# A change to a kernel

A Trainium2 kernel in raw Bass. Each change is traced through the code before it is run; then its result is given, and at the end why.

## The inputs

From the reference program:

~~~python
kernel_name = 'mk_metaformer_d2_conv_nhwc768_r4_f30307'
~~~

The reference program's inputs, by name, type and shape:

~~~text
x: float32 [4, 32, 32, 192]
L0_conv_qkv_w: float32 [576, 192]
L0_conv_qkv_b: float32 [576]
L0_conv_proj_w: float32 [192, 192]
L0_conv_proj_b: float32 [192]
L0_conv_rel_pos_h: float32 [63, 16]
L0_conv_rel_pos_w: float32 [63, 16]
L0_ffn_gate_w: float32 [8, 192]
L0_ffn_gate_bank: float32 [8, 192, 384]
L0_ffn_up_bank: float32 [8, 192, 384]
L0_ffn_down_bank: float32 [8, 384, 192]
L1_conv_qkv_w: float32 [576, 192]
L1_conv_qkv_b: float32 [576]
L1_conv_proj_w: float32 [192, 192]
L1_conv_proj_b: float32 [192]
L1_conv_rel_pos_h: float32 [63, 16]
L1_conv_rel_pos_w: float32 [63, 16]
L1_ffn_ln1_g: float32 [192]
L1_ffn_ln1_b: float32 [192]
L1_ffn_in_w: float32 [576, 192]
L1_ffn_in_b: float32 [576]
L1_ffn_out_w: float32 [192, 192]
L1_ffn_out_b: float32 [192]
L1_ffn_mlp_w1: float32 [192, 768]
L1_ffn_mlp_b1: float32 [768]
L1_ffn_mlp_w2: float32 [768, 192]
L1_ffn_mlp_b2: float32 [192]
L1_ffn_ln2_g: float32 [192]
L1_ffn_ln2_b: float32 [192]
L1_ffn_gate_w: float32 [4, 192]
L1_ffn_gate_b: float32 [4]
L1_ffn_exp_w1: float32 [4, 192, 768]
L1_ffn_exp_b1: float32 [4, 768]
L1_ffn_exp_w2: float32 [4, 768, 192]
L1_ffn_exp_b2: float32 [4, 192]
~~~

## The kernel

This version passes the check below. Parts that the changes do not touch are left out, as marked.

~~~python
from contextlib import ExitStack
import numpy as np
import concourse.bass as bass
from concourse import mybir
F32 = mybir.dt.float32
F16 = mybir.dt.float16
U32 = mybir.dt.uint32
ALU = mybir.AluOpType
ACT = mybir.ActivationFunctionType
AX = mybir.AxisListType
B, SIDE, C, NH, HD = 4, 32, 192, 12, 16
L = SIDE * SIDE
T = B * L
P = 128
TILES = T // P
CHUNK = 512
C0, C1 = P, C - P
GROUPS = 3
GH = NH // GROUPS
GW = GH * HD
KT = L // P
# ... lines 22 to 29 stand in the diff
R_LOW = 97
R_END = R_LOW + HD
QUARTERS = 4
def ts(i, n):
    return bass.ts(i, n)
class Pool:
    def __init__(self, nc, name):
        self.nc, self.name, self.stack, self.sems = nc, name, ExitStack(), []
    def __enter__(self):
        return self
    def __exit__(self, *what):
        if what[0] is None:
            nc, sems = self.nc, self.sems
            with nc.Block() as block:
                @block.sync
                def _(sp):
                    for s in sems:
                        sp.sem_clear(s)
        self.stack.close()
    def sb(self, name, width, dt=F32, parts=P):
        return self.stack.enter_context(self.nc.sbuf_tensor(f"{self.name}_{name}", [parts, width], dt))
    def ps(self, name, width=CHUNK):
        return self.stack.enter_context(self.nc.psum_tensor(f"{self.name}_{name}", [P, width], F32))
    def sem(self, name):
        s = self.stack.enter_context(self.nc.semaphore(f"{self.name}_{name}"))
        self.sems.append(s)
        return s
def linker(engine, sem):
    count = [0]
# ... lines 59 to 63 left out
def layer_norm(nc, name, src, eps, stats, turned_to, ident, gain=None, shift=None, parts=None, inner=None, direct=False):
    with Pool(nc, name) as m:
        mean, mdiff, vsum, var, std, rstd = (m.sb(n, TILES) for n in ("mean", "mdiff", "vsum", "var", "std", "rstd"))
        s_stats, s_chain, s_std = m.sem("stats"), m.sem("chain"), m.sem("std")
        s_norm, s_turned, s_evac = m.sem("norm"), m.sem("turned"), m.sem("evac")
        s_stored = m.sem("stored")
# ... lines 70 to 79 left out
                def moments(turn):
                    link(dve.tensor_tensor(mean[:, :], half[:, 1, :], half[:, 4, :], ALU.add))
                    link(dve.tensor_tensor(mdiff[:, :], half[:, 1, :], half[:, 4, :], ALU.subtract))
                    link(dve.tensor_tensor(vsum[:, :], half[:, 2, :], half[:, 5, :], ALU.add))
                    link(dve.tensor_tensor(mdiff[:, :], mdiff[:, :], mdiff[:, :], ALU.mult))
                    link(dve.tensor_scalar(vsum[:, :], vsum[:, :], 1.0 / C, eps, ALU.mult, ALU.add))
                    link(dve.scalar_tensor_tensor(out=var[:, :], in0=mdiff[:, :], scalar=0.25, in1=vsum[:, :],
                                                  op0=ALU.mult, op1=ALU.add))
                    link(dve.tensor_scalar(mean[:, :], mean[:, :], 0.5, None, ALU.mult))
                    dve.wait_ge(s_std, turn + 1)
                    link(dve.reciprocal(rstd[:, :], std[:, :]))
                    link(dve.tensor_tensor(std[:, :], rstd[:, :], rstd[:, :], ALU.mult))
                    link(dve.tensor_tensor(std[:, :], std[:, :], var[:, :], ALU.mult))
                    link(dve.tensor_scalar(std[:, :], std[:, :], -0.5, 1.5, ALU.mult, ALU.add))
                    link(dve.tensor_tensor(rstd[:, :], rstd[:, :], std[:, :], ALU.mult))
# ... lines 95 to 201 left out
def qkv(nc, name, parts, vt, w, scratch):
    rel = "rel_h" in w
# ... lines 204 to 207 left out
    with Pool(nc, name) as m:
# ... lines 209 to 211 left out
        bqk, bias, bv = m.sb("bqk", GROUPS), m.sb("bias", GROUPS), m.sb("bv", C)
        scale, gain = m.sb("scale", 1), m.sb("gain", 1)
# ... lines 214 to 218 left out
        s_w, s_b, s_tab, s_init, s_tabs = m.sem("w"), m.sem("b"), m.sem("tab"), m.sem("init"), m.sem("tabs")
        s_wh, s_wl, s_bias = m.sem("wh"), m.sem("wl"), m.sem("bias")
        s_qk, s_qt, s_hi, s_lo, s_st = m.sem("qk"), m.sem("qt"), m.sem("hi"), m.sem("lo"), m.sem("st")
        s_v, s_vt = m.sem("v"), m.sem("vt")
        s_rel, s_rhi, s_rlo = m.sem("rel"), m.sem("rhi"), m.sem("rlo")
# ... lines 224 to 235 left out
        with nc.Block() as block:
# ... lines 237 to 277 left out
            def _(pool):
                pool.memset(scale[0:GW, :], float(HD) ** -0.5).then_inc(s_init, 1)
                pool.memset(scale[GW:P, :], 1.0).then_inc(s_init, 1)
# ... lines 281 to 377 left out
            def _(act):
# ... lines 379 to 382 left out
                for c in range(CHUNKS):
                    for g in range(GROUPS):
# ... lines 385 to 390 left out
                        for buf, rows in ((queries, slice(0, GW)), (keys, slice(GW, P))):
                            act.activation(buf[rows, at(c, g)], qp[n % 2][rows, :], ACT.Identity,
                                           bias=bias[rows, g:g + 1], scale=gain[rows, 0:1]).then_inc(s_hi, 1)
# ... lines 394 to 400 left out
                for g in range(GROUPS):
                    for k in range(2):
                        if g:
                            act.wait_ge(s_rst[k], g * 256)
                        for qq in range(8):
                            n = g * 16 + 8 * k + qq
                            act.wait_ge(s_rel, n + 1)
                            src, out, _ = rel_views(rp[qq % 4], rhi[k], rhi[k], k, qq)
                            act.activation(out, src, ACT.Identity).then_inc(s_rhi, 1)
# ... lines 410 to 413 left out
def row_bank(bank, k, j):
    if k == 0:
        return bank[:, :].rearrange("p (b s j x) -> p j b s x", b=B, s=2, j=4)[:, j]
    return bank[:, j * P:(j + 1) * P].rearrange("p (n y) -> p n y", y=QSIDE)
def rel_views(bank, part, high, k, qq):
    half, first = qq // 4, qq % 4 * 4
    if k == 0:
        src = bank[:, :].rearrange("p (b s m) -> p b s m", b=B, s=2)
        where = [t[:, :].rearrange("p (b u s m) -> p u b s m", b=B, u=2, s=2)[
            :, half, :, :, first * QSIDE:(first + 4) * QSIDE] for t in (part, high)]
    else:
        src = bank[:, :].rearrange("p (j n y) -> p n y j", j=4, y=QSIDE)
# ... lines 426 to 432 stand in the diff
        ka = [m.sb(f"ka{u}", 2 * L, F16) for u in range(RING)]
        halves = 2 if rel else 1
        RANK = 64 if rel else HD
        qm = [m.sb(f"qm{u}", halves * L, F16) for u in range(RING)]
        km = [m.sb(f"km{u}", L, F16) for u in range(RING)]
        vs = [m.sb(f"vs{u}", 2 * KT * 32) for u in range(RING)]
        osb = [m.sb(f"o{u}", CHUNK) for u in range(RING)]
        pr = [[m.sb(f"p{h}{k}", L) for k in range(2)] for h in range(2)]
# ... lines 441 to 448 stand in the diff
        s_ones = m.sem("ones")
        s_ld = [m.sem(f"ld{u}") for u in range(RING)]
        s_lm = [m.sem(f"lm{u}") for u in range(RING)]
        s_vs, s_mm, s_mx = m.sem("vs"), m.sem("maxprod"), m.sem("maxima")
        s_chain = m.sem("chain")
        s_m16, s_row, s_qm = m.sem("m16"), m.sem("maxrow"), m.sem("qamax")
        s_s, s_e, s_pv = m.sem("scores"), m.sem("exp"), m.sem("pv")
        s_o, s_at = m.sem("out"), [m.sem(f"maxplaced{k}") for k in range(2)]
        s_st = [m.sem(f"st{u}") for u in range(RING)]
# ... lines 458 to 462 left out
        def queries(h, version, first, count):
            at = (h * versions + version) * L + first
            return slice(at, at + count)
        def load(sp, pair, u):
            heads = bass.ds(pair * 2, 2)
            for part, row in ((0, R_QK), (1, R_QK + HD), (0, R_LOW)):
                sp.dma_start(ka[u][row:row + HD, :].rearrange("p (h n) -> p h n", h=2),
                             scratch["qk"][1, heads, part, :, :].rearrange("h r n -> r h n")).then_inc(s_ld[u], 16)
            if not rel:
                for part, row in ((0, R_QK), (0, R_QK + HD), (1, R_LOW)):
                    sp.dma_start(qa[u][row:row + HD, :].rearrange("p (h n) -> p h n", h=2),
                                 scratch["qk"][0, heads, part, :, :].rearrange("h r n -> r h n")
                                 ).then_inc(s_ld[u], 16)
                return
            for h in range(2):
# ... lines 478 to 483 left out
                for k in range(2):
                    for half in range(2):
                        row = R_REL + 2 * QSIDE * k
# ... lines 487 to 489 left out
                        sp.dma_start(dst, src.broadcast_to([2 * QSIDE, 2, L])).then_inc(s_ld[u], 16)
        def load_maxima(sp, pair, u):
            for h in range(2):
                head = bass.ds(pair * 2 + h, 1)
                base = 64 * h
                sp.dma_start(km[u][base:base + HD, :],
                             scratch["qk"][1, head, 0, :, :].rearrange("a r n -> (a r) n")).then_inc(s_lm[u], 16)
                src = scratch["qk"][0, head, 0, :, :].rearrange("a r n -> (a r) n").unsqueeze(1)
                sp.dma_start(qm[u][base:base + HD, :].rearrange("p (v n) -> p v n", v=halves),
                             src.broadcast_to([HD, halves, L])).then_inc(s_lm[u], 16)
# ... lines 500 to 504 left out
                for half in range(2):
                    row = base + (2 + half) * HD
                    src = scratch["rel"][head, 1, half, 0].rearrange("a r n -> (a r) n").unsqueeze(1)
                    sp.dma_start(qm[u][row:row + QSIDE, :].rearrange("p (v n) -> p v n", v=halves),
                                 src.broadcast_to([QSIDE, halves, L])).then_inc(s_lm[u], 16)
        def place_rows(sp, pair, u):
            sp.wait_ge(s_qm, pair + 1)
            for v in range(versions):
                for h in range(2):
# ... lines 514 to 526 stand in the diff
        def free(item, pair):
            if item[1] == "row":
                return s_qm, pair + (item[0] + 1)
            return s_mx, (pair + item[0]) * MAXES + (item[1] + 1)
        def use_bank(pe, pair, pos, item, u, skip=()):
            started = pair is None
            g = pos if started else len(START) + len(USES) * u + pos
            if item[1] == "row":
# ... lines 535 to 545 left out
            bank, q = mps[g % 3], 0 if started else pair
            v = (u + item[0]) % RING
            if item[1] == "row":
                pe.wait_ge(s_m16, q + (item[0] + 1))
                ins = pe.matmul(bank[0:2 * KT, 0:P], m16[:, :], ident16, start=True, stop=True)
                ins.then_inc(s_row, 1)
            else:
                n = item[1]
                h, qi, c = n % 2, n // 4, n // 2 % 2
                rows = slice(64 * h, 64 * h + RANK)
                q0 = (c if rel else 0) * L + qi * P
                ins = pe.matmul(bank[:, :], qm[v][rows, q0:q0 + P], km[v][rows, c * CHUNK:(c + 1) * CHUNK],
                                start=True, stop=True)
                ins.then_inc(s_mm, 1)
        def score(pe, pair, u, h, kt, first=False):
            if kt == 0:
                pe.wait_ge(s_at[0], (pair + 1) * 32)
            if not first:
                pe.wait_ge(s_e, pair * 16 + (2 * kt + h - 1))
            version = kt * P // Q if rel else 0
            if rel and kt == Q // P:
                pe.wait_ge(s_at[1], (pair + 1) * (32 * (versions - 1)))
            kcol = slice(h * L + kt * P, h * L + (kt + 1) * P)
            for c in range(2):
                ins = pe.matmul(sps[h][:, c * CHUNK:(c + 1) * CHUNK], ka[u][0:R_END, kcol],
                                qa[u][0:R_END, queries(h, version, c * CHUNK, CHUNK)], start=True, stop=True)
            ins.then_inc(s_s, 1)
        def weigh(pe, pair, u, kt):
            pe.wait_ge(s_e, pair * 16 + (2 * kt + 2))
            if kt == 0:
                pe.wait_ge(s_vs, pair * 2 + 2)
                pe.wait_ge(s_o, pair + 1)
            for h in range(2):
                for c in range(2):
                    row = 32 * (2 * h + c)
                    ins = pe.matmul(ops[row:row + 32, :], vs[u][:, (h * KT + kt) * 32:(h * KT + kt + 1) * 32],
                                    pr[h][kt % 2][:, c * CHUNK:(c + 1) * CHUNK], start=kt == 0, stop=kt == KT - 1)
            ins.then_inc(s_pv, 1)
        def pe_pair(pe, turn, pair, u, skip=()):
            pos = 0
            def maxima(steps):
                nonlocal pos
                for item in steps:
                    if item[0] not in skip:
                        if item == (2, 0):
# ... lines 591 to 613 stand in the diff
            dve.wait_ge(s_mm, pair * MAXES + (n + 1))
            dve.tensor_reduce(mx[:, n:n + 1], bank[:, :], AX.X, ALU.max).then_inc(s_mx, 1)
            if n < MAXES - 1:
                return
            dve.wait_ge(s_mx, pair * MAXES + MAXES)
# ... lines 619 to 622 left out
            dve.tensor_scalar(m16[:, :], m32[:, :], -1.0, None, ALU.mult).then_inc(s_m16, 1)
        def act_row(act, pair, u, bank):
            act.wait_ge(s_row, pair + 1)
            act.activation(mrow[u][:, :], bank[0:2 * KT, 0:P], ACT.Copy).then_inc(s_qm, 1)
        def dve_pair(dve, pair, u, skip=()):
            for item in USES:
                if item[0] not in skip and item[1] != "row":
                    dve_max(dve, pair + item[0], item[1], bank_of(u, item))
        def stage_values(pool, pair, u):
            src = vt[:, ts(pair, KT * 2 * HD)].rearrange("p (k f) -> p k f", k=KT)
# ... lines 633 to 643 stand in the diff
                    load_maxima(sp, u, u)
                    for h in range(2 if rel else 0):
                        sp.dma_start(ka[u][R_REL:R_QK, h * L:(h + 1) * L], hot).then_inc(s_ld[u], 16)
                    load(sp, u, u)
                def refill(it, u, last):
# ... lines 649 to 654 left out
                load_maxima(sp, RING, 0)
                place_rows(sp, 1, 1)
                with sp.Fori(1, LAST) as it:
                    for u in range(RING):
                        refill(it, u, False)
# ... lines 660 to 679 stand in the diff
                pe.wait_ge(s_lm[0], 16 * MAX_LOADS + CONST)
                for pos, item in enumerate(START):
                    if item == (1, 0):
                        pe.wait_ge(s_lm[1], 16 * MAX_LOADS + CONST)
                    use_bank(pe, None, pos, item, 0)
                pe.wait_ge(s_ld[0], 16 * LOADS + CONST)
                score(pe, 0, 0, 0, 0, first=True)
                score(pe, 0, 0, 1, 0, first=True)
                with pe.Fori(0, LAST) as it:
                    for u in range(RING):
# ... lines 690 to 695 stand in the diff
                    ones = vs[u][:, :].rearrange("p (k f) -> p k f", f=32)
                    dve.memset(ones[:, :, HD:32], 1.0).then_inc(s_ones, 1)
                    dve.memset(ka[u][R_MAX:R_MAX + 1, :], 1.0).then_inc(s_ones, 1)
                    if not rel:
                        for buf in (qa, ka):
                            dve.memset(buf[u][R_REL:R_QK, :], 0.0).then_inc(s_ones, 1)
# ... lines 702 to 717 stand in the diff
                    act.wait_ge(s_s, pair * 16 + (2 * kt + h + 1))
                    if kt >= 2:
                        act.wait_ge(s_pv, pair * KT + (kt - 1))
                    act.activation(pr[h][kt % 2][:, :], sps[h][:, :], ACT.Exp).then_inc(s_e, 1)
                def sums(turn, pair, u):
                    act.wait_ge(s_pv, pair * KT + KT)
                    act.wait_ge(s_st[u], (turn + 1) * 16)
                    act.activation(osb[u][:, :], ops[:, :], ACT.Copy).then_inc(s_o, 1)
                def store(pair, u):
                    act.wait_ge(s_o, pair + 2)
# ... lines 728 to 744 stand in the diff
                with act.Fori(1, LAST) as it:
                    for u in range(RING):
                        act_pair(it, it * RING + u, u)
                for u in range(RING):
# ... lines 749 to 843 stand in the diff
        self.xt, self.w, self.experts, self.bias, self.b2 = xt, w, experts, bias, b2
        self.iota = iota.unsqueeze(1).broadcast_to([P, 4, E8])
        self.gw = [m.sb("gw0", 32), m.sb("gw1", 32, parts=C1)]
        self.gb = m.sb("gb", experts) if bias is not None else None
        self.b2s = m.sb("b2", experts * C) if b2 is not None else None
        self.logits, self.value, self.comb, self.scaled = (
            m.sb(n, TILES * E8) for n in ("logits", "value", "comb", "scaled"))
        self.one = m.sb("one", TILES)
# ... lines 852 to 855 left out
        self.s_gw, self.s_pad, self.s_begin = m.sem("gw"), m.sem("gwpad"), m.sem("begin")
        self.s_l, self.s_copy, self.s_turned = m.sem("logit"), m.sem("lcopy"), m.sem("lturned")
        self.s_read, self.s_exp, self.s_chain = m.sem("gread"), m.sem("gexp"), m.sem("gchain")
        self.loads = 2 + (bias is not None) + (b2 is not None)
        self.count = (4 if bias is None else 2) + 10 + 5 + (3 if bias is None else 2) + 2
# ... lines 861 to 916 left out
    def exp(self, act):
        act.wait_ge(self.s_begin, 2 + (self.experts < E8))
        act.activation(self.value[:, :], self.value[:, :], ACT.Exp).then_inc(self.s_exp, 1)
    def steps(self, dve, chunk, res):
        done = [0]
# ... lines 922 to 977 left out
W_SCALE = 64.0
def feed_forward(nc, name, parts, room, res, blocks, mt, w_up, w_down, ident, gate_bank=None, b_up=None, gate=None,
                 b_down=None, stats=None, final=None):
# ... lines 981 to 1009 left out
        s_down, s_y, s_bias = m.sem("down"), m.sem("y"), m.sem("bias")
# ... lines 1011 to 1052 left out
            def _(pool):
                if gates:
                    gates.clear(pool)
# ... lines 1056 to 1251 left out
def turn(nc, name, src, parts, ident):
    xa_hi, xa_lo, xb = parts
    with Pool(nc, name) as m:
# ... lines 1255 to 1257 left out
        with nc.Block() as block:
            @block.tensor
            def _(pe):
                for n in range(TILES // 4):
                    if n >= 2:
                        pe.wait_ge(s_lo, 2 * n - 2)
                    for j in range(4):
                        t = 4 * n + j
                        pe.transpose(t0[n % 2][:, j * P:(j + 1) * P], src[:, t * C:t * C + C0], ident)
                        ins = pe.transpose(t1[n % 2][0:C1, j * P:(j + 1) * P], src[:, t * C + C0:(t + 1) * C], ident)
                    ins.then_inc(s_t, 1)
            @block.scalar
            def _(act):
                for n in range(TILES // 4):
                    act.wait_ge(s_t, n + 1)
                    cols = slice(n * CHUNK, (n + 1) * CHUNK)
                    act.activation(xa_hi[:, cols], t0[n % 2][:, :], ACT.Identity).then_inc(s_hi, 1)
                    act.activation(xb[0:C1, cols], t1[n % 2][0:C1, :], ACT.Identity).then_inc(s_hi, 1)
            @block.vector
            def _(dve):
                for n in range(TILES // 4):
                    cols = slice(n * CHUNK, (n + 1) * CHUNK)
                    dve.wait_ge(s_hi, 2 * n + 2)
                    dve.tensor_tensor(xa_lo[:, cols], t0[n % 2][:, :], xa_hi[:, cols], ALU.subtract).then_inc(s_lo, 1)
                    dve.tensor_tensor(xb[C1:P, cols], t1[n % 2][0:C1, :], xb[0:C1, cols],
                                      ALU.subtract).then_inc(s_lo, 1)
def build(nc, a, out, stop=99):
    with ExitStack() as ctx:
        def sb(name, width, dt=F32, parts=P):
            return ctx.enter_context(nc.sbuf_tensor(name, [parts, width], dt))
        x = sb("x", TILES * C)
        y = sb("y", TILES * C)
        vt = sb("vt", TILES * C)
        xt = [sb("xt0", T), sb("xt1", T)]
        ident, ident16 = sb("ident", P), sb("ident16", P, F16)
        iota, cols = sb("iota", 8), sb("cols", 8)
        stats = sb("stats", TILES * 6)
        scratch = {
            "qk": nc.dram_tensor("qk_parts", [2, B * NH, 2, HD, L], F16, kind="Internal").ap(),
            "rel": nc.dram_tensor("rel_parts", [B * NH, 2, 2, 2, QSIDE, L], F16, kind="Internal").ap(),
# ... lines 1298 to 1303 stand in the diff
            with nc.Block() as block:
                @block.vector
                def _(dve):
                    for n in range(4):
                        dve.wait_ge(s_x[n], 16)
                        for t in range(8 * n, 8 * n + 8):
                            dve.bn_stats(stats[:, ts(t, 6)], x[:, ts(t, C)]).then_inc(s_bn, 1)
                @block.sync
                def _(sp):
                    for n in range(4):
                        sp.dma_start(x[:, n * 8 * C:(n + 1) * 8 * C].rearrange("p (t f) -> p t f", t=8),
                                     a["x"][n * 8 * P:(n + 1) * 8 * P, :].rearrange("(t p) f -> p t f", p=P)
                                     ).then_inc(s_x[n], 16)
                    sp.dma_start(ident[:, :], a["ident"]).then_inc(s_in, 16)
                    sp.dma_start(ident16[:, :], a["ident16"]).then_inc(s_in, 16)
                    sp.dma_start(iota[:, :], a["iota"].broadcast_to([P, 8])).then_inc(s_in, 16)
                    for k, key in enumerate(("ln1_g", "ln1_b", "ln2_g", "ln2_b")):
                        sp.dma_start(cols[:, 2 * k:2 * k + 1], a[key][0:C0, :]).then_inc(s_in, 16)
                        sp.dma_start(cols[0:C1, 2 * k + 1:2 * k + 2], a[key][C0:C, :]).then_inc(s_in, 16)
                    sp.wait_ge(s_in, 11 * 16)
        idn = ident[:, :]
        def thirds(tile):
            wide = tile[:, :].bitcast(F16)
            return [wide[:, T * k:T * (k + 1)] for k in range(3)]
        parts = thirds(vt)
        hidden = [t[:, :].bitcast(F16) for t in xt]
        room = [t[:, 0:T].bitcast(F16) for t in (xt[0], xt[1], y)]
        stages = []
        def conv(l):
            w = {k: a[f"{l}_{k}"] for k in ("wqk", "bqk", "wv", "bv", "rel_h", "rel_w")}
# ... lines 1334 to 1342 stand in the diff
                                           gate=dict(xt=xt, w=a["f0_gate"], experts=8, iota=iota[:, :]),
                                           stats=stats))
        conv("c1")
        w1 = {k: a[f"f1_{k}"] for k in ("wqk", "bqk", "wv", "bv")}
        def hidden_qkv():
            with nc.sbuf_tensor("f1_parts", [P, TILES * C], F32) as wide:
                layer_norm(nc, "h", y, 1e-5, stats, xt, idn, gain=cols[:, 0:2], shift=cols[:, 2:4],
# ... lines 1350 to 1357 stand in the diff
                                         parts=parts))
        stages.append(lambda: feed_forward(nc, "moe", parts, hidden, y, 4, 6, a["exp_w1"], a["exp_w2"], idn, b_up=a["exp_b1"],
                                           gate=dict(xt=xt, w=a["f1_gate"], experts=4, iota=iota[:, :], bias=a["f1_gate_b"],
                                                     b2=a["exp_b2"]), final=(x, out)))
        for s in stages[:stop]:
            s()
def _attn(inputs, l, qkv_w, qkv_b, proj_w, proj_b):
    w, bias = np.asarray(inputs[qkv_w]), np.asarray(inputs[qkv_b])
    q, k, v = w[0:C], w[C:2 * C], w[2 * C:]
    bq, bk = bias[0:C], bias[C:2 * C]
    groups = [slice(GW * g, GW * (g + 1)) for g in range(GROUPS)]
# ... lines 1369 to 1404 left out
    row, column = (np.equal.outer(np.arange(QSIDE), t) for t in (token % Q // QSIDE, token % QSIDE))
# ... lines 1406 to 1421 left out
~~~

## The check

Each version is built for the chip and then run in the instruction-level simulator with its race detector on. The run must end, and the outputs must be finite and agree with the reference within bounds. A version can fail by a data race, a semaphore race, a deadlock, NaN or inf, wrong values, a read of memory that it has not written, or a refusal by the build. The simulator fills memory that was never written with NaN and refuses most reads of bytes that still belong to an earlier tile.

## Change 1, to the kernel above

~~~diff
--- before.py
+++ after.py
@@ -22,8 +22,8 @@
 QSIDE = SIDE // 2
 Q = QSIDE * QSIDE
 PAIRS = B * NH // 2
-EARLY_HEADS = (B - 1) * NH
 RING = 3
+HALF, HALVES = C // 2, 2 * B
 R_REL = 0
 R_QK = 64
 R_MAX = 96
@@ -426,7 +426,8 @@
         where = [t[:, :].rearrange("p (n s y x) -> p s n y x", s=2, y=QSIDE, x=QSIDE)[
             :, half, :, :, first:first + 4] for t in (part, high)]
     return src, where[0], where[1]
-def attention(nc, name, vt, rel, scratch, hot, ident16, room=None, spots=None):
+def attention(nc, name, vt, rel, scratch, hot, ident16, by_pool, res, wo, bo, stats=None, room=None, spots=None, spare=None,
+              ctx=None):
     with Pool(nc, name) as m:
         versions = QUARTERS if rel else 1
         qa = room or [m.sb(f"qa{u}", 2 * L, F16) for u in range(RING)]
@@ -441,8 +442,22 @@
         mx = m.sb("mx", 2 * KT * 2)
         m32, m16 = m.sb("m32", 2 * KT), m.sb("m16", 2 * KT, F16)
         mrow = [m.sb(f"mrow{u}", P, F16, parts=2 * KT) for u in range(RING)]
-        z, rz = m.sb("z", CHUNK), m.sb("rz", CHUNK)
-        s_z, s_rz, s_rzst = m.sem("z"), m.sem("rz"), m.sem("rzst")
+        z, rz = m.sb("z", 64, parts=HALF), m.sb("rz", 64, parts=HALF)
+        num, inv = ([spare[0:HALF, k * L:(k + 1) * L] for k in range(2)] if spare is not None else
+                    [m.sb(f"t{k}", L, parts=HALF)[:, :] for k in range(2)])
+        xh, xl = ctx or [m.sb(f"x{k}", HALVES * L, F16, parts=HALF)[:, :] for k in range(2)]
+        pw = m.sb("pw", 2 * C, parts=HALF)
+        pwh, pwl = (m.sb(n, 2 * C, F16, parts=HALF) for n in ("pwh", "pwl"))
+        bias = m.sb("bias", C)
+        s_rz = m.sem("rz")
+        by_sync = {k: m.sem(f"{k}sync") for k in by_pool}
+        m.sems += by_pool.values()
+        s_mul, s_xh, s_x = m.sem("mul"), m.sem("xh"), m.sem("x")
+        s_mul7, s_xh7, s_x7 = ([m.sem(f"{n}{c}") for c in range(2)] for n in ("mullast", "xhlast", "xlast"))
+        s_pw, s_pwh, s_pwl, s_bias = m.sem("pw"), m.sem("pwh"), m.sem("pwl"), m.sem("bias")
+        s_y, s_add, s_bn = m.sem("y"), m.sem("add"), m.sem("bn")
+        heads = scratch["o"].rearrange("a (h c r) n -> (a h) c r n", h=2, c=2)
+        zheads = scratch["rz"].rearrange("(h c) n -> h (c n)", c=2)
         sps = [m.ps(f"s{h}", L) for h in range(2)]
         mps = [m.ps(f"m{k}") for k in range(3)]
         ops = m.ps("o")
@@ -514,13 +529,12 @@
                     sp.dma_start(qa[u][R_MAX:R_MAX + 1, queries(h, v, 0, L)],
                                  mrow[u][h * KT:(h + 1) * KT, :]).then_inc(s_at[v > 0], 16)
         EARLY = 14
-        counts = [(2, 0, 0, 0)] + (KT - 2) * [(0, 2, 2, 0)] + [(0, 2, 2, 2)]
         ROWS = 5
         items, PLAN = [(1, n) for n in range(EARLY, MAXES)] + [(2, n) for n in range(EARLY)], []
-        for kt in range(KT):
-            PLAN.append([[items.pop(0) for _ in range(c)] for c in counts[kt]])
-            if kt == ROWS:
-                PLAN[kt][2] += [(1, "row")]
+        for step in range(1, KT + 1):
+            PLAN.append([[items.pop(0) for _ in range(2)] for _ in range(2)])
+            if step == ROWS:
+                PLAN[-1][1] += [(1, "row")]
         assert not items
         USES = [item for steps in PLAN for step in steps for item in step]
         START = [(0, n) for n in range(MAXES)] + [(0, "row")] + [(1, n) for n in range(EARLY)]
@@ -591,23 +605,17 @@
                             pe.wait_ge(s_lm[(u + 2) % RING], (turn + (u + 2) // RING + 1) * (16 * MAX_LOADS) + CONST)
                         use_bank(pe, pair, pos, item, u, skip)
                     pos += 1
-            for kt in range(KT):
-                if kt:
-                    score(pe, pair, u, 0, kt)
-                maxima(PLAN[kt][0])
-                if kt:
-                    score(pe, pair, u, 1, kt)
-                maxima(PLAN[kt][1])
-                if kt:
-                    weigh(pe, pair, u, kt - 1)
-                if kt == KT - 1 and 1 not in skip:
+            for step in range(1, KT + 1):
+                if step < KT:
+                    for h in range(2):
+                        score(pe, pair, u, h, step)
+                elif 1 not in skip:
                     pe.wait_ge(s_ld[(u + 1) % RING], (turn + (u + 1) // RING + 1) * (16 * LOADS) + CONST)
-                    score(pe, pair + 1, (u + 1) % RING, 0, 0)
-                maxima(PLAN[kt][2])
-            weigh(pe, pair, u, KT - 1)
-            if 1 not in skip:
-                score(pe, pair + 1, (u + 1) % RING, 1, 0)
-            maxima(PLAN[KT - 1][3])
+                    for h in range(2):
+                        score(pe, pair + 1, (u + 1) % RING, h, 0)
+                maxima(PLAN[step - 1][0])
+                weigh(pe, pair, u, step - 1)
+                maxima(PLAN[step - 1][1])
         def bank_of(u, item):
             return mps[(len(START) + len(USES) * u + USES.index(item)) % 3]
         def dve_max(dve, pair, n, bank):
@@ -633,11 +641,78 @@
             for h in range(2):
                 dst = vs[u][:, h * KT * 32:(h + 1) * KT * 32].rearrange("p (k f) -> p k f", k=KT)
                 pool.tensor_copy(dst[:, :, 0:HD], src[:, :, h * HD:(h + 1) * HD]).then_inc(s_vs, 1)
+        def sums_of(i):
+            return row_sums(scratch)[bass.ds(i * (4 * RING), 4 * RING), :].rearrange("r (q n) -> r q n", n=64)
+        def load_sums(queue, i, s):
+            queue.dma_start(z[:, :], sums_of(i)).then_inc(s["z"], 16)
+            for c in range(2):
+                queue.dma_start(num[:, c * CHUNK:(c + 1) * CHUNK], heads[bass.ds(i * (2 * RING), 2 * RING), c, 0:HD, :]
+                                ).then_inc(s["numinv"], 16)
+        def load_inverses(queue, i, done, s, stored):
+            queue.wait_ge(s_rz, done)
+            queue.dma_start(scratch["rz"][bass.ds(i * (4 * RING), 4 * RING), :].rearrange("r (q n) -> r q n", n=64),
+                            rz[:, :]).then_inc(s["rzst"], 16)
+            queue.wait_ge(s["rzst"], stored * 16)
+            queue.dma_start(inv, zheads[bass.ds(i * (2 * RING), 2 * RING), :].unsqueeze(1).broadcast_to(
+                [2 * RING, HD, L])).then_inc(s["numinv"], 16)
+        def invert(dve, s, done):
+            dve.wait_ge(s["z"], done * 16)
+            dve.reciprocal(rz[:, :], z[:, :]).then_inc(s_rz, 1)
+        def project(pe):
+            pe.wait_ge(s_pwl, 1)
+            pe.wait_ge(s_e, PAIRS * 16)
+            for i in range(TILES // 2):
+                b = i // (KT // 2)
+                if i % (KT // 2) == 0 and b < B - 1:
+                    pe.wait_ge(s_x, 2 * b + 2)
+                elif b == B - 1 and i % 2 == 0:
+                    pe.wait_ge(s_x, HALVES - 1)
+                    pe.wait_ge(s_x7[i % (KT // 2) // 2], 1)
+                if i >= 4:
+                    pe.wait_ge(s_add, i - 3)
+                bank = yp[i % 4]
+                for t in range(2 * i, 2 * i + 2):
+                    out = bank[:, t % 2 * C:(t % 2 + 1) * C]
+                    for j in range(2):
+                        at = slice((2 * b + j) * L + t % KT * P, (2 * b + j) * L + (t % KT + 1) * P)
+                        w = slice(j * C, (j + 1) * C)
+                        pe.matmul(out, xh[:, at], pwh[:, w], start=j == 0, stop=False)
+                        pe.matmul(out, xh[:, at], pwl[:, w], start=False, stop=False)
+                        ins = pe.matmul(out, xl[:, at], pwh[:, w], start=False, stop=j == 1)
+                ins.then_inc(s_y, 1)
+        def add(dve, i):
+            dve.wait_ge(s_y, i + 1)
+            if i % 2 == 0:
+                dve.wait_ge(s_bias, i // 2 + 1)
+            cols = slice(2 * i * C, 2 * (i + 1) * C)
+            dve.scalar_tensor_tensor(out=res[:, cols], in0=yp[i % 4][:, 0:2 * C], scalar=1.0 / W_SCALE,
+                                     in1=res[:, cols], op0=ALU.mult, op1=ALU.add).then_inc(s_add, 1)
+            if i:
+                moments(dve, i - 1)
+        def moments(dve, i):
+            if stats is None:
+                return
+            dve.wait_ge(s_add, i + 1)
+            for t in range(2 * i, 2 * i + 2):
+                dve.bn_stats(stats[:, ts(t, 6)], res[:, ts(t, C)]).then_inc(s_bn, 1)
+        def scale_last(engine, c):
+            cols = slice(c * CHUNK, (c + 1) * CHUNK)
+            engine.wait_ge(by_sync["numinv"], 48)
+            engine.tensor_tensor(num[:, cols], num[:, cols], inv[:, cols], ALU.mult).then_inc(s_mul7[c], 1)
+        def low_last(engine, c):
+            cols, at = slice(c * CHUNK, (c + 1) * CHUNK), slice((HALVES - 1) * L + c * CHUNK,
+                                                                (HALVES - 1) * L + (c + 1) * CHUNK)
+            engine.wait_ge(s_xh7[c], 1)
+            engine.tensor_tensor(xl[:, at], num[:, cols], xh[:, at], ALU.subtract).then_inc(s_x7[c], 1)
+        yp = [sps[k // 2][:, k % 2 * CHUNK:(k % 2 + 1) * CHUNK] for k in range(4)]
         LAST = PAIRS // RING - 1
         LATE = [()] * (RING - 2) + [(2,), (1, 2)]
         with nc.Block() as block:
             @block.sync
             def _(sp):
+                for j in range(2):
+                    sp.dma_start(pw[:, j * C:(j + 1) * C], wo[j * HALF:(j + 1) * HALF, :]).then_inc(s_pw, 16)
+                sp.dma_start(bias[:, :], bo.broadcast_to([P, C])).then_inc(s_pw, 16)
                 for u in range(RING):
                     for h in range(2 if rel else 0):
                         sp.dma_start(km[u][64 * h + HD:64 * h + 64, :], spots).then_inc(s_lm[u], 16)
@@ -660,20 +735,37 @@
                 for u in range(RING):
                     refill(LAST, u, u == RING - 1)
                 place_rows(sp, PAIRS - 1, RING - 1)
+                sp.wait_ge(s_x, HALVES - 1)
                 for u in range(RING):
-                    sp.wait_ge(s_st[u], 16 * (EARLY_HEADS // 2 // RING + 1))
-                sp.dma_start(z[0:2 * EARLY_HEADS, :], row_sums(scratch)[0:2 * EARLY_HEADS, :]).then_inc(s_z, 16)
-                sp.wait_ge(s_rz, 1)
-                sp.dma_start(scratch["rz"][0:2 * EARLY_HEADS, :], rz[0:2 * EARLY_HEADS, :]).then_inc(s_rzst, 16)
-                sp.wait_ge(s_rzst, 16)
+                    sp.wait_ge(s_st[u], 16 * (PAIRS // RING + 1))
+                load_sums(sp, HALVES - 1, by_sync)
+                load_inverses(sp, HALVES - 1, HALVES, by_sync, 1)
             @block.gpsimd
             def _(pool):
                 for u in range(RING):
                     stage_values(pool, u, u)
+                pool.wait_ge(s_pw, 3 * 16)
+                for n in range(TILES // 4):
+                    tiles = res[:, 4 * n * C:4 * (n + 1) * C].rearrange("p (t f) -> p t f", t=4)
+                    pool.tensor_tensor(tiles, tiles, bias[:, :].unsqueeze(1).broadcast_to([P, 4, C]),
+                                       ALU.add).then_inc(s_bias, 1)
                 with pool.Fori(1, PAIRS // RING) as it:
                     for u in range(RING):
                         pool.wait_ge(s_pv, it * (KT * RING) + KT * (u + 1 - RING))
                         stage_values(pool, it * RING + u, u)
+                    for u in range(RING):
+                        pool.wait_ge(s_st[u], it * 16 + 16)
+                    load_sums(pool, it - 1, by_pool)
+                    load_inverses(pool, it - 1, it, by_pool, it)
+                    pool.wait_ge(by_pool["numinv"], it * 48)
+                    pool.tensor_tensor(num, num, inv, ALU.mult).then_inc(s_mul, 1)
+                    pool.wait_ge(s_mul, it)
+                    pool.tensor_copy(xh[:, ts(it - 1, L)], num).then_inc(s_xh, 1)
+                    pool.wait_ge(s_xh, it)
+                    pool.tensor_tensor(xl[:, ts(it - 1, L)], num, xh[:, ts(it - 1, L)], ALU.subtract).then_inc(s_x, 1)
+                    pool.wait_ge(s_x, it)
+                scale_last(pool, 1)
+                low_last(pool, 1)
             @block.tensor
             def _(pe):
                 pe.wait_ge(s_ones, ONES)
@@ -690,6 +782,7 @@
                         pe_pair(pe, it, it * RING + u, u)
                 for u in range(RING):
                     pe_pair(pe, LAST, LAST * RING + u, u, LATE[u])
+                project(pe)
             @block.vector
             def _(dve):
                 for u in range(RING):
@@ -702,16 +795,32 @@
                 for u in range(RING):
                     dve.sem_inc(s_st[u], 16)
                 dve.sem_inc(s_o, 1)
+                dve.wait_ge(s_pwh, 1)
+                dve.scalar_tensor_tensor(out=pwl[:, :], in0=pw[:, :], scalar=W_SCALE, in1=pwh[:, :],
+                                         op0=ALU.mult, op1=ALU.subtract).then_inc(s_pwl, 1)
                 for pos, item in enumerate(START):
                     if item[1] != "row":
                         dve_max(dve, item[0], item[1], mps[pos % 3])
-                with dve.Fori(0, LAST) as it:
+                for u in range(RING):
+                    dve_pair(dve, u, u)
+                with dve.Fori(1, LAST) as it:
                     for u in range(RING):
+                        if u == 1:
+                            invert(dve, by_pool, it)
                         dve_pair(dve, it * RING + u, u)
                 for u in range(RING):
+                    if u == 1:
+                        invert(dve, by_pool, LAST)
                     dve_pair(dve, LAST * RING + u, u, LATE[u])
-                dve.wait_ge(s_z, 16)
-                dve.reciprocal(rz[0:2 * EARLY_HEADS, :], z[0:2 * EARLY_HEADS, :]).then_inc(s_rz, 1)
+                for i in range(TILES // 2):
+                    if i == 4:
+                        invert(dve, by_sync, 1)
+                    if i == 8:
+                        scale_last(dve, 0)
+                        low_last(dve, 0)
+                    add(dve, i)
+                moments(dve, TILES // 2 - 1)
+                dve.wait_ge(s_add, TILES // 2)
             @block.scalar
             def _(act):
                 def exp(pair, kt, h):
@@ -728,17 +837,17 @@
                     act.dma_start(scratch["o"][bass.ds(pair, 1)].rearrange("a p n -> (a p) n"),
                                   osb[u][:, :]).then_inc(s_st[u], 16)
                 def act_pair(turn, pair, u, first=False, last=False):
-                    exp(pair, 0, 0)
-                    if not first:
-                        sums(turn - (u == 0), pair - 1, (u - 1) % RING)
                     for kt in range(KT):
-                        if kt:
-                            exp(pair, kt, 0)
-                        exp(pair, kt, 1)
+                        for h in range(2):
+                            exp(pair, kt, h)
+                        if kt == 0 and not first:
+                            sums(turn - (u == 0), pair - 1, (u - 1) % RING)
                         if kt == 1 and not first:
                             store(pair - 1, (u - 1) % RING)
                         if kt == ROWS and not last:
                             act_row(act, pair + 1, (u + 1) % RING, bank_of(u, (1, "row")))
+                act.wait_ge(s_pw, 3 * 16)
+                act.activation(pwh[:, :], pw[:, :], ACT.Identity, scale=W_SCALE).then_inc(s_pwh, 1)
                 act_row(act, 0, 0, mps[START.index((0, "row")) % 3])
                 for u in range(RING):
                     act_pair(0, u, u, first=u == 0)
@@ -749,95 +858,12 @@
                     act_pair(LAST, LAST * RING + u, u, last=u == RING - 1)
                 sums(LAST, PAIRS - 1, RING - 1)
                 store(PAIRS - 1, RING - 1)
-                for u in range(RING):
-                    act.wait_ge(s_st[u], 16 * (PAIRS // RING + 1))
+                for c in range(2):
+                    act.wait_ge(s_mul7[c], 1)
+                    act.activation(xh[:, (HALVES - 1) * L + c * CHUNK:(HALVES - 1) * L + (c + 1) * CHUNK],
+                                   num[:, c * CHUNK:(c + 1) * CHUNK], ACT.Copy).then_inc(s_xh7[c], 1)
 def row_sums(scratch):
     return scratch["o"].rearrange("a (s r) n -> (a s) r n", r=32)[:, HD, :]
-def project(nc, name, res, w, b, scratch, stats=None):
-    with Pool(nc, name) as m:
-        rows = 2 * (B * NH - EARLY_HEADS)
-        z, rz = m.sb("z", P), m.sb("rz", P)
-        pw = [m.sb("pw0", C), m.sb("pw1", C, parts=C1)]
-        bias = m.sb("bias", C)
-        groups = T // CHUNK
-        num = [[m.sb(f"num{k}{n}", CHUNK, parts=(C0, C1)[k]) for k in range(2)] for n in range(groups)]
-        inv = [[m.sb(f"inv{k}{n}", CHUNK, parts=(C0, C1)[k]) for k in range(2)] for n in range(groups)]
-        yp = [m.ps(f"y{u}") for u in range(4)]
-        s_w, s_z, s_rz, s_rzst = m.sem("w"), m.sem("z"), m.sem("rz"), m.sem("rzst")
-        s_ld = [m.sem(f"ld{n}") for n in range(groups)]
-        s_at, s_y, s_add, s_bias, s_bn = (m.sem(n) for n in ("at", "y", "add", "bias", "bn"))
-        heads = scratch["o"].rearrange("a (h c r) n -> (a h) c r n", h=2, c=2)
-        zheads = scratch["rz"].rearrange("(h c) n -> h c n", c=2)
-        with nc.Block() as block:
-            @block.sync
-            def _(sp):
-                sp.dma_start(z[0:4 * rows, :], row_sums(scratch)[2 * EARLY_HEADS:, :].rearrange(
-                    "r (q n) -> r q n", n=P)).then_inc(s_z, 16)
-                sp.dma_start(pw[0][:, :], w[0:C0, :]).then_inc(s_w, 16)
-                sp.dma_start(pw[1][:, :], w[C0:C, :]).then_inc(s_w, 16)
-                sp.dma_start(bias[:, :], b.broadcast_to([P, C])).then_inc(s_w, 16)
-                for n in range(groups):
-                    if n == EARLY_HEADS // NH * 2:
-                        sp.wait_ge(s_rz, 1)
-                        sp.dma_start(scratch["rz"][2 * EARLY_HEADS:, :].rearrange("r (q n) -> r q n", n=P),
-                                     rz[0:4 * rows, :]).then_inc(s_rzst, 16)
-                        sp.wait_ge(s_rzst, 16)
-                    for k, (h0, hs) in enumerate(((0, 8), (8, 4))):
-                        at = slice(n // 2 * NH + h0, n // 2 * NH + h0 + hs)
-                        sp.dma_start(num[n][k][:, :], heads[at, n % 2, 0:HD, :]).then_inc(s_ld[n], 16)
-                        sp.dma_start(inv[n][k][:, :],
-                                     zheads[at, n % 2, :].unsqueeze(1).broadcast_to([hs, HD, CHUNK])
-                                     ).then_inc(s_ld[n], 16)
-            @block.gpsimd
-            def _(pool):
-                pool.wait_ge(s_w, 3 * 16)
-                for n in range(groups):
-                    tiles = res[:, 4 * n * C:4 * (n + 1) * C].rearrange("p (t f) -> p t f", t=4)
-                    pool.tensor_tensor(tiles, tiles, bias[:, :].unsqueeze(1).broadcast_to([P, 4, C]),
-                                       ALU.add).then_inc(s_bias, 1)
-                    pool.wait_ge(s_bias, n + 1)
-            @block.vector
-            def _(dve):
-                def scale(n):
-                    dve.wait_ge(s_ld[n], 64)
-                    for k in range(2):
-                        dve.tensor_tensor(num[n][k][:, :], num[n][k][:, :], inv[n][k][:, :],
-                                          ALU.mult).then_inc(s_at, 1)
-                def moments(n):
-                    if stats is None:
-                        return
-                    dve.wait_ge(s_add, 2 * n + 2)
-                    for t in range(4 * n, 4 * n + 4):
-                        dve.bn_stats(stats[:, ts(t, 6)], res[:, ts(t, C)]).then_inc(s_bn, 1)
-                dve.wait_ge(s_z, 16)
-                dve.reciprocal(rz[0:4 * rows, :], z[0:4 * rows, :]).then_inc(s_rz, 1)
-                for n in range(groups):
-                    if n == 0:
-                        scale(0)
-                    if n + 1 < groups:
-                        scale(n + 1)
-                    dve.wait_ge(s_bias, n + 1)
-                    for i in range(2 * n, 2 * n + 2):
-                        dve.wait_ge(s_y, i + 1)
-                        pair = res[:, 2 * i * C:2 * (i + 1) * C]
-                        dve.tensor_tensor(pair, pair, yp[i % 4][:, 0:2 * C], ALU.add).then_inc(s_add, 1)
-                    if n:
-                        moments(n - 1)
-                moments(groups - 1)
-            @block.tensor
-            def _(pe):
-                pe.wait_ge(s_w, 3 * 16)
-                for n in range(groups):
-                    pe.wait_ge(s_at, 2 * n + 2)
-                    for i in range(2 * n, 2 * n + 2):
-                        if i >= 4:
-                            pe.wait_ge(s_add, i - 3)
-                        for t in range(2 * i, 2 * i + 2):
-                            for k in range(2):
-                                ins = pe.matmul(yp[i % 4][:, t % 2 * C:(t % 2 + 1) * C],
-                                                num[n][k][:, t % 4 * P:(t % 4 + 1) * P], pw[k][:, :],
-                                                start=k == 0, stop=k == 1)
-                        ins.then_inc(s_y, 1)
 E8 = 8
 class Gates:
     def __init__(self, m, xt, w, experts, iota, bias=None, b2=None):
@@ -1298,6 +1324,7 @@
             "o": nc.dram_tensor("o_sums", [B * NH // 2, P, CHUNK], F32, kind="Internal").ap(),
             "rz": nc.dram_tensor("rz_rows", [2 * B * NH, CHUNK], F32, kind="Internal").ap(),
         }
+        by_pool = {k: ctx.enter_context(nc.semaphore(f"{k}_by_pool")) for k in ("z", "rzst", "numinv")}
         with Pool(nc, "start") as m:
             s_in, s_bn = m.sem("in"), m.sem("bn")
             s_x = [m.sem(f"x{n}") for n in range(4)]
@@ -1334,9 +1361,8 @@
             w["own"] = a["own"]
             stages.append(lambda: layer_norm(nc, l + "ln", x, 1e-6, stats, xt, idn, parts=thirds(y), direct=True))
             stages.append(lambda: qkv(nc, l + "qkv", thirds(y), vt, w, scratch))
-            stages.append(lambda: attention(nc, l + "att", vt, True, scratch, a["hot"], ident16[:, :], room,
-                                            a["spots"]))
-            stages.append(lambda: project(nc, l + "proj", x, a[f"{l}_wo"], a[f"{l}_bo"], scratch, stats))
+            stages.append(lambda: attention(nc, l + "att", vt, True, scratch, a["hot"], ident16[:, :], by_pool, x, a[f"{l}_wo"],
+                                            a[f"{l}_bo"], stats, room, a["spots"], spare=y[:, T:T + 2 * L]))
         conv("c0")
         stages.append(lambda: layer_norm(nc, "f0ln", x, 1e-5, stats, xt, idn, parts=parts))
         stages.append(lambda: feed_forward(nc, "f0", parts, hidden, x, 8, 3, a["f0_up"], a["f0_down"], idn, gate_bank=a["f0_bank"],
@@ -1350,8 +1376,8 @@
                            parts=thirds(wide), inner=x)
                 qkv(nc, "f1qkv", thirds(wide), vt, w1, scratch)
         stages.append(hidden_qkv)
-        stages.append(lambda: attention(nc, "f1att", vt, False, scratch, None, ident16[:, :]))
-        stages.append(lambda: project(nc, "f1proj", y, a["f1_wo"], a["f1_bo"], scratch))
+        stages.append(lambda: attention(nc, "f1att", vt, False, scratch, None, ident16[:, :], by_pool, y, a["f1_wo"], a["f1_bo"],
+                                        ctx=[t[0:HALF, :] for t in hidden]))
         stages.append(lambda: turn(nc, "f1turn", y, parts, idn))
         stages.append(lambda: feed_forward(nc, "mlp", parts, hidden, y, 1, 6, a["mlp_w1"], a["mlp_w2"], idn, b_up=a["mlp_b1"], b_down=a["mlp_b2"], stats=stats))
         stages.append(lambda: layer_norm(nc, "xm", y, 1e-5, stats, xt, idn, gain=cols[:, 4:6], shift=cols[:, 6:8],
~~~

### Trace

1. The diff, hunk by hunk.
 - Constants: `EARLY_HEADS` goes; `HALF`=96 and `HALVES`=8 come.
 - Signature: `attention` gains the projection's operands.
 - Allocation: z/rz become [96,64]; num, inv, xh, xl, pw, pwh, pwl, bias and about twenty semaphores are added, and `by_pool` joins `m.sems`.
 - PLAN: two slots per step instead of four; the row item sits at step 5.
 - `pe_pair`: both heads' scores, then maxima, weigh, maxima.
 - Helpers: sums, inverses, project, add, last half.
 - Engine streams: sync, pool, PE, DVE and ACT extended; ACT pair order changed.
 - The old `project` function removed; build and the call sites rewired.

2. Does SBUF hold the conv attention? Outside: x, y, vt 73728, xt 32768, ident 512, ident16 256, iota and cols 64, stats 768, giving 108096. Inside, with `room` given: ka 12288, qm 12288, km, vs and osb 6144 each, pr 16384, mx, m32, m16 and mrow 992, z and rz 512, xh and xl 32768, pw 1536, pwh and pwl 1536, bias 768, giving 97504. The sum is 205600, against about 208 KiB = 212992 usable on the Trainium skill's SBUF page. It fits by about 7,200 bytes. In f1, `ctx` removes 32768, and qa, num and inv add less. PSUM stays at 4+3+1 banks, since `yp` only views `sps`.

3. Do the borrowed buffers overlap live data? `spare=y[:, T:T + 2 * L]` is columns 4096..6143 of 6144; `room` takes y[:, 0:4096]. They are disjoint. In f1, xh and xl are xt viewed as F16, 8192 wide = 8*1024, and the printed f1 attention uses xt for nothing else.

4. PLAN: 18 items (1,14..31) and 14 items (2,0..13), four per step over 8 steps, empties exactly, so the assert holds. USES has 33 entries, a multiple of 3, so bank rotation is the same for each u. Row is index 20, after (1,31) at 17. PE counts `pos` in the same flattened order. The reuse waits at 535-545 are left out, but they serve the list through `free`. In the last turn, u=1 skips the 2-items; row's bank predecessor is index 17, which is not skipped.

5. Can PE and ACT block each other in the new order? Score (kt,0) waits s_e ≥ 16p+2kt-1, which is exp(kt-1,0); h=1 waits one more. Next-pair scores wait 16p+15 and 16p+16. exp(2) needs weigh(0), issued in step 1 before scores(2). weigh(p,0) needs `s_o` ≥ p+1, from sums(p-1), which ACT does after exp(p,0,1); sums needs s_pv = 8p, weigh(p-1,7), issued in step 8. Row: PE issues it in step 5, and `act_row` follows exp(5,1). Index 23 reuses its bank in step 6 after weigh(5), which needs only exp(5,1). No cycle appears.

6. pr reuse: exp(p,0,h) writes pr[h][0] with no s_pv wait. Its last reader is weigh(p-1,6), step 7. The awaited score(p,0,h) is issued in step 8, and matmuls complete in program order by the TensorE page, so its s_s covers the read. pr[h][1] is covered by sums' `act.wait_ge(s_pv, pair * KT + KT)`, before exp(p,1,0).

7. Pool loop, it=1: stages pairs 3..5, waits each s_st[u] ≥ 32 (initial 16 plus turn 0's store), loads rows 0..11 and heads 0..5. z reaches 16; DVE inverts before `dve_pair` of pair 4; pool waits s_rz ≥ 1, stores, waits rzst 16, loads inv; numinv reaches 48 by three DMAs. At it=4: s_st 80, z 64, s_rz 4, numinv 192. At it=7: s_st 128, numinv 336. Is z refilled under a reader? The next load follows s_rz ≥ it and s_x ≥ it. rz is rewritten only after z(it+1), issued after rzst was waited. num and inv are rewritten after s_x.

8. Does DVE's invert hang? At it=1 it stands after dve_pair(3). Pool needs pair 2's store, made by ACT after exp(3,1,·), which needs nothing later from DVE. Staging of 3..5 precedes the pool's waits. DVE's Fori inverts 1..6, the tail 7, sync's 8. sp waits `s_rz` ≥ 8 = HALVES. Closed.

9. The last half: sp waits s_x ≥ 7, and s_st ≥ 144 = initial 16 plus eight stores. z gives 16; DVE inverts at i=4, reachable because project's i=0..3 need only s_x ≥ 2. At i=8 `scale_last` waits numinv 48, then ACT converts c=0, DVE subtracts; pool and ACT do c=1. ACT waits c=0 first, and DVE reaches it after add(7), which needs s_x ≥ 4. PE i=12 waits s_x7[0] for tiles 24..27, i=14 s_x7[1] for 28..31. Columns match.

10. Layout: `ds(i*6, 6)` gives batch i//2, half i%2; `wo[j*96:(j+1)*96]` holds those heads' rows. The sum rows are (h,c) per pair, so `"(h c) n -> h (c n)"` restores 1024 tokens per head. K is 96 and F16, output 192 columns, two tiles in 384 of 512. Each group closes before the next start clears bits, and bits alone are cleared, not data. 64w is undone by `1.0 / W_SCALE`.

11. Banks: project waits s_e ≥ 384, so every exp has left `sps`; i ≥ 4 waits add(i-4). add reads after s_y with one PSUM operand. Bias: pool's eight adds, DVE waits s_bias i//2+1. pw is read by DVE after s_pwh, which ACT raised after s_pw 48. GpSimd's new compute touches SBUF only: res, bias, num, inv, xh, xl.

12. Removed waits and the clears: ACT's final s_st wait is replaced by sp's 144. z, rzst, numinv of both sets and s_pw are all met inside the block, so the exit clears follow every DMA increment. `by_pool` returns to zero for the next attention, in which counts start at 1 again.

13. Left-out refill lines 649-654 pace qa, ka, qm and km. The order of scores and of maxima is unchanged, so counts on s_s or s_mm keep their meaning; the lines themselves cannot be judged.

14. Nothing found fails. The riskiest new access is the pool's refill of num and z beside DVE and the sync queue. It is closed by `pool.wait_ge(s_x, it)`, `sp.wait_ge(s_x, HALVES - 1)` and the s_rz waits. The residual risk lies in the unseen refill and bank waits and in the SBUF margin. The forecast is a pass.

Verdict before the run: it passes the check (chance of passing: 82 in 100).

### Result

The version failed with a semaphore race.

~~~text
SemaphoreRace: Pool (I-14596) drains, which waits for semaphore $100 z_by_pool to reach 224, the software DGE's count for the DMAs it queued on it, but the semaphore is at 112 after being decremented or cleared without a dma_reset: on hardware Pool is still waiting (dma_reset the semaphore before clearing it).
~~~

## Trying a fix

Pool's drain expects z_by_pool at 224, the software DGE's running count, but finds 112. One attention queues seven z loads from Pool, in `pool.Fori(1, PAIRS // RING)`: 7 * 16 = 112. The semaphore is made once in `build` and serves c0, c1 and f1. The added line `m.sems += by_pool.values()` makes the exit of the first attention clear it through `sp.sem_clear(s)`, while the queue's own count stays at 112. After the second attention that count is 224 and the semaphore again 112. Trace step 12 took the clear as harmless. rzst and numinv have the same slip. A repair in which Pool queues DMAs on the same semaphores again must keep semaphore and queue counts equal. Leaving all three uncleared, with Pool's and DVE's waits offset by the earlier rounds, does so in printed code and needs no reset whose call is not printed. The sync set is queued by SP and keeps its clear.

~~~diff
--- before.py
+++ after.py
@@ -428,5 +428,5 @@
     return src, where[0], where[1]
 def attention(nc, name, vt, rel, scratch, hot, ident16, by_pool, res, wo, bo, stats=None, room=None, spots=None, spare=None,
-              ctx=None):
+              ctx=None, earlier=0):
     with Pool(nc, name) as m:
         versions = QUARTERS if rel else 1
@@ -452,5 +452,5 @@
         s_rz = m.sem("rz")
         by_sync = {k: m.sem(f"{k}sync") for k in by_pool}
-        m.sems += by_pool.values()
+        before = earlier * (PAIRS // RING - 1)
         s_mul, s_xh, s_x = m.sem("mul"), m.sem("xh"), m.sem("x")
         s_mul7, s_xh7, s_x7 = ([m.sem(f"{n}{c}") for c in range(2)] for n in ("mullast", "xhlast", "xlast"))
@@ -757,6 +757,6 @@
                         pool.wait_ge(s_st[u], it * 16 + 16)
                     load_sums(pool, it - 1, by_pool)
-                    load_inverses(pool, it - 1, it, by_pool, it)
-                    pool.wait_ge(by_pool["numinv"], it * 48)
+                    load_inverses(pool, it - 1, it, by_pool, it + before)
+                    pool.wait_ge(by_pool["numinv"], (it + before) * 48)
                     pool.tensor_tensor(num, num, inv, ALU.mult).then_inc(s_mul, 1)
                     pool.wait_ge(s_mul, it)
@@ -807,9 +807,9 @@
                     for u in range(RING):
                         if u == 1:
-                            invert(dve, by_pool, it)
+                            invert(dve, by_pool, it + before)
                         dve_pair(dve, it * RING + u, u)
                 for u in range(RING):
                     if u == 1:
-                        invert(dve, by_pool, LAST)
+                        invert(dve, by_pool, LAST + before)
                     dve_pair(dve, LAST * RING + u, u, LATE[u])
                 for i in range(TILES // 2):
@@ -1363,5 +1363,6 @@
             stages.append(lambda: qkv(nc, l + "qkv", thirds(y), vt, w, scratch))
             stages.append(lambda: attention(nc, l + "att", vt, True, scratch, a["hot"], ident16[:, :], by_pool, x, a[f"{l}_wo"],
-                                            a[f"{l}_bo"], stats, room, a["spots"], spare=y[:, T:T + 2 * L]))
+                                            a[f"{l}_bo"], stats, room, a["spots"], spare=y[:, T:T + 2 * L],
+                                            earlier=("c0", "c1").index(l)))
         conv("c0")
         stages.append(lambda: layer_norm(nc, "f0ln", x, 1e-5, stats, xt, idn, parts=parts))
@@ -1378,5 +1379,5 @@
         stages.append(hidden_qkv)
         stages.append(lambda: attention(nc, "f1att", vt, False, scratch, None, ident16[:, :], by_pool, y, a["f1_wo"], a["f1_bo"],
-                                        ctx=[t[0:HALF, :] for t in hidden]))
+                                        ctx=[t[0:HALF, :] for t in hidden], earlier=2))
         stages.append(lambda: turn(nc, "f1turn", y, parts, idn))
         stages.append(lambda: feed_forward(nc, "mlp", parts, hidden, y, 1, 6, a["mlp_w1"], a["mlp_w2"], idn, b_up=a["mlp_b1"], b_down=a["mlp_b2"], stats=stats))
~~~

The drains should find 112, 224 and 336 on z and rzst, and 336, 672 and 1008 on numinv, matching what Pool queued. Each wait adds 0, 7 or 14 earlier rounds, so none passes on an old count; s_rz stays local and is still cleared. No memory or semaphore is added. The risks are a rule that semaphores end at zero, and a later fault that the early stop hid, in f1 above all. Chance of passing: 80 in 100.

The patched version passed the check.

The run confirms that the build and the simulator's check pass with the three Pool-side semaphores never cleared and their waits offset; the patched version was not run on a chip. The patch cures the fault without adding order and keeps the whole design of the change. It gives up returning these semaphores to zero after an attention, and `earlier` must match the order of the stages.

## Why change 1 failed

The rule comes from the message: a semaphore on which Pool's software DGE queued DMAs needs a `dma_reset` before it is cleared if Pool queues DMAs on it again, because the DGE keeps its own count of what it queued.

Before the change no printed line issues a DMA from Pool. The cleared DMA semaphores in the printed lines served the sync and scalar queues. By the message a chip would be left with Pool still waiting.

The trace in hindsight. Step 12 went wrong. It concluded: "`by_pool` returns to zero for the next attention, in which counts start at 1 again." The clear was tested only for order against the increments; it was assumed that clearing the semaphore's value resets everything that counts on it. No step asked what Pool's software DGE keeps for its own queue. Step 14 then forecast a pass and placed the remaining risk only in the unseen waits and the SBUF margin.

The printed code pointed there. `by_pool` is made in `build`, outside every `Pool`, while `by_sync` is made afresh in each attention, so the diff treats semaphores of Pool-issued DMAs apart. Yet `m.sems += by_pool.values()` puts them through `sem_clear`, with no `dma_reset` in the printed lines.

Step 7 counted numinv correctly to 336 at it=7, but for one attention only. Carrying each final count into the next attention was the missing step; the patched version does that in its waits.

To carry over. When a change moves DMAs to the Pool queue, follow the software DGE's running count on each of their semaphores past every clear or decrement: a `sem_clear` without `dma_reset` leaves that count ahead of the semaphore. If Pool queues DMAs on the semaphore again, either issue the `dma_reset` before the clear, or do not clear the semaphore and offset the later waits on it.
